# A change to a kernel

A Trainium2 kernel in raw Bass. Each change is traced through the code before it is run; then its result is given, and at the end why.

## The inputs

The reference program's inputs, by name, type and shape:

~~~text
L0_attn_x: float32 [4, 256, 256]
L0_attn_q_kernel: float32 [16, 256, 128]
L0_attn_kv_kernel: float32 [2, 8, 256, 128]
L0_attn_out_kernel: float32 [16, 128, 256]
L0_attn_q_norm_scale: float32 [128]
L0_attn_k_norm_scale: float32 [128]
L0_ffn_w_gate: float32 [256, 1024]
L0_ffn_w_up: float32 [256, 1024]
L0_ffn_w_down: float32 [1024, 256]
L1_attn_W_K: float32 [16, 128, 256]
L1_attn_W_Q: float32 [16, 128, 256]
L1_attn_W_V: float32 [16, 128, 256]
L1_attn_W_O: float32 [256, 2048]
L1_ffn_W1: float32 [1024, 256]
L1_ffn_W2: float32 [256, 1024]
L1_ffn_W3: float32 [1024, 256]
~~~

## The kernel

This version passes the check below. Parts that the changes do not touch are left out, as marked.

~~~python
from contextlib import ExitStack
import concourse.bass as bass
from concourse import mybir
F32 = mybir.dt.float32
F32R = mybir.dt.float32r
BF16 = mybir.dt.bfloat16
U8, U16 = mybir.dt.uint8, mybir.dt.uint16
ALU = mybir.AluOpType
ACT = mybir.ActivationFunctionType
P = 128
D = 256
NC = D // P
TOK = 1024
TILES = TOK // P
DH = 128
PAIRS = 8
UNITS = 8 * PAIRS
# ... lines 18 to 22 left out
HIGH = 3.0e38
MASKED = -1.0e30
WA = (1024, 1536)
# ... lines 26 to 38 stand in the diff
WARM_UP = (11, 2, 3)
HI_HI, HI_LO, LO_HI = (0, 0), (0, 1), (1, 0)
PASSES = (HI_HI, HI_LO, LO_HI)
def live(it, c):
    return it is not None or 0 <= c < UNITS
def need(eng, sem, it, c, per=1):
    if it is not None:
        eng.wait_ge(sem, it * (LOOP_STEP * per) + max(c, 1))
    elif c > 0:
        eng.wait_ge(sem, c)
def need_pairs(eng, sem, it, c, per_pair):
    if it is not None:
        eng.wait_ge(sem, it * (2 * per_pair) + c)
# ... lines 52 to 60 stand in the diff
            return ctx.enter_context(nc.sbuf_tensor(name, shape, dt))
        def sem(name):
            return ctx.enter_context(nc.semaphore(name))
        bank = [ctx.enter_context(nc.psum_tensor(f"bank{i}", [P, 512], F32)) for i in range(8)]
        S_BANK, PJ_BANK, TQ_BANK, PT_BANK, O_BANK, OP_BANK = 0, 2, 4, 5, 6, 7
# ... lines 66 to 69 left out
        a_w = [[sb(f"a_{part}{s}", [P, WA_FFN], F32R) for part in ("hi", "lo")] for s in range(2)]
        b_w = [[sb(f"b_{part}{s}", [P, WB_FFN], F32R) for part in ("hi", "lo")] for s in range(2)]
        with ExitStack() as whole:
# ... lines 73 to 75 left out
            last = sb1("hid_last", [P, 4, 512])
            raw_b = sb1("raw_b", [P, 2, WB_FFN])
# ... lines 78 to 98 left out
        def v_plain(L, slot, t):
            if L == 0:
                return v0[:, slot, t, :]
            return v[:, slot, t // 2 if L == 1 and slot == 0 else t, :]
        enc = [sb("enc_hi", [P, 2, TOK], F32R), sb("enc_lo", [P, 2, TOK], F32R)]
        scores = sb("scores", [P, 2, 384])
        probs = sb("probs", [P, 4, 384])
        probs_t = sb("probs_t", [P, 2, 384])
        blocks = sb("blocks", [P, 2, 384])
        arrived = sb("arrived", [P, 4, 384])
        blank = probs[:, 0, :].bitcast(BF16)
        negmax = sb("negmax", [P, 2, 2])
        rowsum = sb("rowsum", [P, 16, 2])
        rinv = sb("rinv", [P, 16, 2])
# ... lines 113 to 143 left out
        encf = [e[:, :, :].rearrange("p h t -> p (h t)").rearrange("p (j t) -> p j t", j=4) for e in enc]
        w2_a = sb("w2_a", [P, 8, D])
        with ExitStack() as first_layer:
            def sb0(name, shape):
                return first_layer.enter_context(nc.sbuf_tensor(name, shape, F32))
            rot_a = sb0("rot_a", [P, 2, 384])
            rot_b = sb0("rot_b", [P, 2, 384])
            cos_t = sb0("cos_t", [P, 2, 3, DH])
# ... lines 152 to 160 stand in the diff
        w2_b = work[:, 0:8 * D].rearrange("p (a d) -> p a d", d=D)
        s_x = [sem(f"x_loaded{i}") for i in range(5)]
        s_ident, s_rope, s_mask = sem("identity_loaded"), sem("rotation_loaded"), sem("masks_loaded")
        s_scl, s_w2 = sem("scales_loaded"), sem("w2_loaded")
        s_zero, s_half, s_scq = (sem(n) for n in ("zero_set", "half_set", "qscale_made"))
        s_sin, s_cos, s_second = (sem(n) for n in ("sin_made", "cos_made", "second_head_tables"))
        ln = {n: sem("ln_" + n) for n in ("stats", "mv", "ve", "r", "xn", "turned", "hi", "lo")}
        names = ("scores", "max", "exp", "rinv", "pt", "ptev", "pv", "ehi", "elo", "op", "opadd0", "opadd",
                 "proj", "vproj", "qkev", "vev", "sq", "ms", "rp", "rot", "radd", "roped", "tq", "tqev",
                 "a0hi", "a0", "ahi", "a", "bhi", "b", "ptlo", "vlo", "qklo", "tqlo")
        at = [{n: sem(f"L{L}_{n}") for n in names} for L in range(2)]
        raw_as = [[sem(f"L{L}_raw_a{s}") for s in range(2)] for L in range(2)]
        raw_bs = [[sem(f"L{L}_raw_b{s}") for s in range(2)] for L in range(2)]
        fnames = ("whi", "w", "gate", "up", "silu", "h", "abs", "cmp", "hs", "hi", "lo", "whi2", "w2", "down", "xadd")
        ff = [{n: sem(f"F{f}_{n}") for n in fnames} for f in range(2)]
        s_late, s_late_hi, s_late_lo = (sem("late_columns_" + n) for n in ("loaded", "high", "low"))
# ... lines 177 to 185 stand in the diff
            first = [("a9", 1, c, c) for c in range(0, main, 512)]
            ps = first + late[1] if f == 0 else late[0] + late[1] + first
            if f == 1:
                ps += [(f"b{s}", s, c, c) for s in range(2) for c in (0, 512)]
            return ps
        pieces = [ffn_pieces(f) for f in range(2)]
        POOL_PIECES = 2
        def pieces_until(f, last):
            return max(i + 1 for i, p in enumerate(pieces[f]) if p[0] == last)
        def need_pieces(eng, f, last):
            n = pieces_until(f, last)
            if f == 0 and n > POOL_PIECES:
                eng.wait_ge(ff[0]["w2"], n - POOL_PIECES)
            else:
                eng.wait_ge(ff[f]["w"], n)
# ... lines 201 to 205 left out
        def ln_dve_ve(dve, st, t):
            dve.wait_ge(ln["mv"], 8 * st + t + 1)
            nc.vector.tensor_scalar(ln_ve[:, t:t + 1], ln_mv[:, t, 1:2], LN_EPS, None, ALU.add).then_inc(ln["ve"], 1)
# ... lines 209 to 229 left out
        def ln_dve_scale(dve, st, t):
            i = 8 * st + t
            dve.wait_ge(ln["r"], i + 1)
            if i >= 4:
                dve.wait_ge(ln["turned"], i - 3)
            nc.vector.tensor_scalar(xn[:, t % 4, :], x[:, t, :], ln_mv[:, t, 0:1], ln_r[:, t:t + 1],
                                    ALU.subtract, ALU.mult).then_inc(ln["xn"], 1)
        def ln_pe(pe, st, t, bk):
            i = 8 * st + t
            pe.wait_ge(ln["xn"], i + 1)
            for c in range(NC):
                mm = pe.transpose(bank[bk][:, c * P:(c + 1) * P], xn[:, t % 4, c * P:(c + 1) * P], ident)
            mm.then_inc(ln["turned"], 1)
        def ln_act(act, st, t, bk):
            i = 8 * st + t
            act.wait_ge(ln["turned"], i + 1)
            src = bank[bk][:, 0:D].rearrange("p (c t) -> p c t", c=NC)
            nc.scalar.copy(xT[0][:, :, t * P:(t + 1) * P], src).then_inc(ln["hi"], 1)
        def ln_dve_lo(dve, st, t, bk):
            i = 8 * st + t
            dve.wait_ge(ln["hi"], i + 1)
            src = bank[bk][:, 0:D].rearrange("p (c t) -> p c t", c=NC)
            nc.vector.tensor_tensor(xT[1][:, :, t * P:(t + 1) * P], src, xT[0][:, :, t * P:(t + 1) * P].bitcast(F32),
                                    ALU.subtract).then_inc(ln["lo"], 1)
        def v_bank(m):
            return bank[(TQ_BANK, PT_BANK)[m % 2]]
        def output_bank(m):
# ... lines 257 to 262 stand in the diff
                u = c % 8
                b, hh = u // 2, u % 2
                need(pe, s["max"], it, 2 * c - 2, 2)
                lo = it is not None or c >= SPLIT_SCORES
                if L == 0:
                    need(pe, s["tqev"], it, c - hh + 2)
                    if lo:
                        need(pe, s["tqlo"], it, c - hh + 2 - SPLIT_SCORES)
                    q, k = hh, 2
                else:
                    need(pe, s["qkev"], it, c - u + 4 * (b // 2) + 2 * hh + 2)
# ... lines 274 to 276 left out
                ps, ts = bank[S_BANK + c % 2], slice(b * P, (b + 1) * P)
                pe.matmul(ps[:, 0:128], qk1[:, 0, q, ts], qk1[:, 0, k, ts], start=True, stop=True)
                if lo:
                    for i, (l, r) in enumerate(PASSES):
# ... lines 281 to 284 left out
                        mm = pe.matmul(ps[:, 128:384], lhs, rhs, start=i == 0, stop=i == 2)
                else:
                    mm = pe.matmul(ps[:, 128:384], qk1[:, 1, q, ts], qk1[:, :, k, ts], start=True, stop=True)
                mm.then_inc(s["scores"], 1)
        def pe_output(pe, L, it, c):
            s = at[L]
            m = c - 6
            if live(it, m):
                t, slot = m % 8, (m // 8) % 2
                need(pe, s["elo"], it, m - t % 2 + 2)
                if t == 0:
                    need_pairs(pe, s["b"], it, 4 * (m // 8 + 1), 4)
                if m == SECOND_OUTPUT_FROM:
# ... lines 298 to 305 stand in the diff
                        pe.wait_ge(s["vlo"], UNITS // 2)
                    else:
                        pe.wait_ge(s["tqlo"], UNITS - SPLIT_SCORES)
# ... lines 309 to 330 stand in the diff
        def pe_values(pe, L, it, c):
            s = at[L]
            m = c - 3
            if live(it, m):
# ... lines 335 to 354 stand in the diff
            if L == 0:
                m = c + 3
                if live(it, m):
# ... lines 358 to 361 left out
                    for j in range(3):
                        mm = pe.transpose(bank[TQ_BANK][:, j * P:(j + 1) * P], rot_a[:, m % 2, j * P:(j + 1) * P], ident)
                    mm.then_inc(s["tq"], 1)
# ... lines 365 to 367 left out
        def pe_slot(pe, L, it, c):
# ... lines 369 to 379 left out
            if live(it, m):
                t, slot = m % 8, (m // 8) % 2
                if t == 0:
# ... lines 383 to 385 left out
                    else:
                        need_pairs(pe, s["a"], it, 4 * (m // 8), 4)
                if it is None and m < 8 and (L == 1 or m >= 2):
                    ready = m + 1 if L == 0 else 4 * (m // 4 + 1)
                    pe.wait_ge(ln["lo"], 16 * L + ready)
# ... lines 391 to 398 stand in the diff
                    for i, (g, (l, r)) in enumerate(order):
                        if it is None and m < 2 and g == 0:
                            if (l, r) == HI_HI:
                                pe.wait_ge(s["a0hi"], 1)
                            elif (l, r) == HI_LO:
                                pe.wait_ge(s["a0"], 1)
                            elif m == 0:
                                pe_warm_up(pe, WARM_UP[2])
                            pe.wait_ge(ln["lo" if l else "hi"], m + 1)
                        mm = pe.matmul(ps[:, :], xT[l][:, g, t * P:(t + 1) * P], a_w[slot][r][:, g * 512:(g + 1) * 512],
                                       start=i == 0, stop=i == 5)
                else:
# ... lines 411 to 414 left out
                    for i, (g, (l, r)) in enumerate([(g, p) for g in range(NC) for p in PASSES]):
                        mm = pe.matmul(ps[:, :], a_w[slot][l][:, g * 768 + w * P:g * 768 + (w + 1) * P],
                                       xT[r][:, g, half * 512:(half + 1) * 512], start=i == 0, stop=i == 5)
                mm.then_inc(s["proj"], 1)
# ... lines 419 to 423 left out
            if L == 1:
                m = c + 5
                if live(it, m):
                    t, slot = m % 8, (m // 8) % 2
                    if it is None and m < 8:
                        pe.wait_ge(ln["lo"], 16 + 4 * (m // 4 + 1))
                    need(pe, s["vev"], it, m - 1)
                    need_pairs(pe, s["vlo"], it, m // 2, 4)
                    for i, (g, (l, r)) in enumerate([(g, p) for g in range(NC) for p in PASSES]):
                        mm = pe.matmul(v_bank(m)[:, 0:D], xT[l][:, g, t * P:(t + 1) * P],
                                       a_w[slot][r][:, g * 768 + 512:(g + 1) * 768], start=i == 0, stop=i == 5)
                    mm.then_inc(s["vproj"], 1)
            pe_turn_probs(pe, L, it, c)
            pe_values(pe, L, it, c)
# ... lines 438 to 470 stand in the diff
                u = m % 8
                b, hh = u // 2, u % 2
                need(act, s["pv"], it, m + 1)
                need(act, s["op"], it, m - hh - 6)
                nc.scalar.copy(enc[0][:, hh, b * D:(b + 1) * D], bank[O_BANK][:, 0:D]).then_inc(s["ehi"], 1)
        def act_slot(act, L, it, c):
            s = at[L]
# ... lines 478 to 486 stand in the diff
                need(act, s["proj"], it, m + 1)
                if L == 0:
                    need(act, s["ms"], it, m - 1)
                    for a in range(3):
# ... lines 491 to 498 stand in the diff
                    need(act, s["scores"], it, m - t + 4 * half - 4)
                    if it is None and m == 0:
                        act.wait_ge(ff[0]["down"], 8)
                    src = bank[PJ_BANK + m % 2][:, :].rearrange("p (b s d) -> p s b d", b=2, s=2)
                    dst = qk1[:, :, w, half * D:(half + 1) * D].rearrange("p s (b d) -> p s b d", b=2)
                    if it is None and m < SPLIT_SCORES:
                        nc.scalar.copy(dst, src).then_inc(s["qkev"], 1)
                    else:
                        nc.scalar.copy(dst[:, 0, :, :], src[:, 0, :, :])
                        if w % 2 == 0:
                            hi = q_part(0, w // 2)[:, half * D:(half + 1) * D].rearrange("p (b d) -> p b d", b=2)
                            nc.scalar.copy(hi, src[:, 1, :, :]).then_inc(s["qkev"], 1)
                        else:
                            nc.scalar.copy(k_part(0, w // 2, half), bank[PJ_BANK + m % 2][:, :]).then_inc(s["qkev"], 1)
# ... lines 513 to 516 left out
                    need(act, s["pv"], it, m - t % 2 - 14)
                    if it is None and m == 0:
                        act.wait_ge(ff[0]["cmp"], 12)
                    elif it is None and m == 8:
# ... lines 521 to 530 stand in the diff
                if live(it, m):
                    t = m % 8
                    need(act, s["tq"], it, m + 1)
                    need(act, s["scores"], it, m - t % 2 - 6)
                    src = bank[TQ_BANK][:, 0:384].rearrange("p (a t) -> p a t", a=3)
                    ts, odd = slice(t // 2 * P, (t // 2 + 1) * P), t % 2
                    if it is None and m < SPLIT_SCORES:
                        nc.scalar.copy(qk1[:, odd, 0:3, ts], src).then_inc(s["tqev"], 1)
                    else:
                        nc.scalar.copy(k0_parts[:, 0, t * P:(t + 1) * P], src[:, 2, :])
                        if odd:
                            nc.scalar.copy(q_parts[:, 0:2, ts], src[:, 0:2, :]).then_inc(s["tqev"], 1)
                        else:
                            nc.scalar.copy(qk1[:, 0, 0:3, ts], src).then_inc(s["tqev"], 1)
            if L == 0 and it is None and UNITS - 2 <= c < UNITS:
                act_late_hi(act, c - UNITS + 2)
            if c >= TAIL_SLOT:
                act_turned(act, L, it, c - 2)
                if L == 0:
# ... lines 550 to 558 stand in the diff
                                         bias=negmax[:, c % 2, r:r + 1], scale=-1.0,
# ... lines 560 to 577 stand in the diff
                                               op1=ALU.add).then_inc(s["opadd" if hh else "opadd0"], 1)
        def dve_enc_lo(dve, L, it, c):
            s, m = at[L], c - 4
            if live(it, m):
                w = m % 8
                need(dve, s["ehi"], it, m + 1)
                dst = slice((w // 2) * D, (w // 2 + 1) * D)
                nc.vector.tensor_tensor(enc[1][:, w % 2, dst], bank[O_BANK][:, 0:D], enc[0][:, w % 2, dst].bitcast(F32),
                                        ALU.subtract).then_inc(s["elo"], 1)
        def dve_turned_lo(dve, L, it, m):
# ... lines 588 to 602 stand in the diff
                need(dve, s["scores"], it, c + 1)
                need(dve, s["exp"], it, 2 * c - 2, 2)
                if L == 0:
                    need(dve, s["rp"], it, c - c % 2 + 2)
        def dve_maxima(dve, L, it, c):
            s = at[L]
            if live(it, c):
                b, hh = c % 8 // 2, c % 2
                for r, (c0, c1) in enumerate(((0, 128), (128, 384))):
                    scale = rms_r[:, 2 * b + r, hh:hh + 1] if L == 0 else -float(DH) ** -0.5
                    nc.vector.tensor_tensor_reduce(out=scores[:, c % 2, c0:c1], in0=bank[S_BANK + c % 2][:, c0:c1],
                                                   in1=mask[L][:, c0:c1], scale=scale, scalar=HIGH, op0=ALU.add, op1=ALU.min,
                                                   accum_out=negmax[:, c % 2, r:r + 1]).then_inc(s["max"], 1)
        def dve_heads_lo(dve, L, it, c):
            s, m = at[L], c + 2
            if L == 0 and (it is not None or SPLIT_SCORES <= m < UNITS):
                t = m % 8
                ts = slice(t // 2 * P, (t // 2 + 1) * P)
                need(dve, s["tqev"], it, m + 1)
                if t % 2:
                    nc.vector.tensor_tensor(q_parts[:, 2:4, ts], bank[TQ_BANK][:, 0:D].rearrange("p (a t) -> p a t", a=2),
                                            q_parts[:, 0:2, ts].bitcast(F32), ALU.subtract)
                nc.vector.tensor_tensor(k0_parts[:, 1, t * P:(t + 1) * P], bank[TQ_BANK][:, 256:384],
                                        k0_parts[:, 0, t * P:(t + 1) * P].bitcast(F32), ALU.subtract).then_inc(s["tqlo"], 1)
        def dve_slot(dve, L, it, c):
            s = at[L]
            if c < TAIL_SLOT:
                dve_residual(dve, L, it, c, 0)
# ... lines 631 to 636 stand in the diff
                dve_heads_lo(dve, L, it, c)
            else:
# ... lines 639 to 651 left out
            if live(it, m):
                t = m % 8
                if L == 1 and (it is not None or m >= SPLIT_SCORES):
                    need(dve, s["qkev"], it, m + 1)
                    half, w = t // 4, t % 4
                    if w % 2 == 0:
                        cs = slice(half * D, (half + 1) * D)
                        parts = [q_part(i, w // 2)[:, cs].rearrange("p (b d) -> p b d", b=2) for i in range(2)]
                        src = bank[PJ_BANK + m % 2][:, :].rearrange("p (b s d) -> p s b d", b=2, s=2)[:, 1, :, :]
                    else:
                        parts = [k_part(i, w // 2, half) for i in range(2)]
                        src = bank[PJ_BANK + m % 2][:, :]
# ... lines 664 to 671 stand in the diff
                    need(dve, s["tq"], it, m - 1)
                    nc.vector.tensor_tensor(rot_a[:, m % 2, :], ps[:, 0:384],
                                            cos_t[:, t % 2, :, :].rearrange("p a d -> p (a d)"), ALU.mult)
                    if it is None and m < FIRST_MEANS:
                        dve.wait_ge(s["sq"], 3 * m + 3)
                        nc.vector.tensor_tensor(meansq[:, m % 2, :], sumsq[:, m % 2, :], rms_eps[:, :], ALU.add).then_inc(s["ms"], 1)
                    need(dve, s["radd"], it, m - 1)
                    nc.vector.tensor_tensor(
# ... lines 680 to 690 stand in the diff
            nc.gpsimd.tensor_tensor(lo, src, hi.bitcast(F32), ALU.subtract).then_inc(s_lo, 1)
        def pool_slot(pool, L, it, c):
            s = at[L]
            if L == 0:
                m = c + 3
                if live(it, m):
                    t = m % 8
                    if it is not None or m >= FIRST_MEANS:
                        need(pool, s["sq"], it, 3 * m + 3, 3)
                        nc.gpsimd.tensor_tensor(meansq[:, m % 2, :], sumsq[:, m % 2, :], rms_eps[:, :], ALU.add).then_inc(s["ms"], 1)
# ... lines 701 to 704 left out
                    nc.gpsimd.tensor_tensor(rot_a[:, m % 2, :], rot_a[:, m % 2, :], rot_b[:, m % 2, :],
                                            ALU.add).then_inc(s["radd"], 1)
                    need(pool, s["radd"], it, m + 1)
                    need(pool, s["rp"], it, m + 1)
                    nc.gpsimd.tensor_tensor(rot_a[:, m % 2, 256:384], rot_a[:, m % 2, 256:384],
                                            rms_r[:, t, 2:3].broadcast_to([P, DH]), ALU.mult).then_inc(s["roped"], 1)
            m = c + 5
            second = L == 1 and it is None and -2 <= c < 2
            if second or (it is not None or 8 <= m < 64) and m % 2 == 0:
                pair, part = (1, c + 2) if second else (m // 8 + 1, m % 8 // 2)
                w, slot = WA[L] // 4, pair % 2
# ... lines 716 to 730 left out
            if c in FIRST_B if first else (it is not None or -8 <= m < 56) and m % 2 == 0:
                pair, part = (0, FIRST_B.index(c) + 1) if first else (m // 8 + 1, m % 8 // 2)
                pool_b(pool, L, it, pair, part)
        def pool_b(pool, L, it, pair, part):
            s = at[L]
            w, slot = WB // 4, pair % 2
# ... lines 737 to 753 left out
        def pe_gate_up(pe, f, k, tiles=range(4)):
# ... lines 755 to 757 left out
            for j in tiles:
# ... lines 759 to 778 left out
                elif i == 0:
                    pe.wait_ge(L["max"], 2 * UNITS)
                    if f == 1:
                        pe.wait_ge(s_hadev, 4)
# ... lines 783 to 789 stand in the diff
                for up in range(2):
                    ps = bank[2 * r + up]
                    for q, (g, (l, rr)) in enumerate([(g, p) for g in range(NC) for p in PASSES]):
                        c0 = g * HID + up * 512 + j * P
                        mm = pe.matmul(ps[:, :], a_w[t][l][:, c0:c0 + P], xT[rr][:, g, th * 512:(th + 1) * 512],
                                       start=q == 0, stop=q == 5)
                    mm.then_inc(s["up" if up else "gate"], 1)
                turns = (((), (4,), (5,), (6,), (7,)) if f == 0 else ((4,), (5, 6), (7,), ()))
                if i < len(turns):
                    for tile in turns[i]:
                        if tile == 4:
                            pe.wait_ge(L["elo"], UNITS)
                        elif tile == 5:
                            pe.wait_ge(L["opadd"], UNITS)
# ... lines 804 to 806 left out
        def pe_gate_up_part(pe, half):
            s, cs = ff[0], slice(half * D, (half + 1) * D)
            pe.wait_ge(ln["lo"], 8 + 2 * (half + 1))
            for up in range(2):
                for q, (g, (l, rr)) in enumerate([(g, p) for g in range(NC) for p in PASSES]):
                    c0 = g * HID + up * 512
                    mm = pe.matmul(bank[up][:, cs], a_w[0][l][:, c0:c0 + P], xT[rr][:, g, cs], start=q == 0, stop=q == 5)
# ... lines 814 to 838 left out
        def pe_down(pe, f, k, tiles=range(4)):
            s, L = ff[f], at[f]
            t = k % 2
            for tt in tiles:
# ... lines 843 to 857 left out
                if f == 0:
                    for j in range(4):
                        mm = pe.matmul(bank[6 + d % 2][:, 0:D], hidden(0, k, j)[:, tt * P:(tt + 1) * P],
# ... lines 861 to 868 left out
        def pe_last_down0(pe, tt):
# ... lines 870 to 872 left out
            for j in range(4):
                if tt == 0:
                    pe.wait_ge(ff[0]["hs"], 12 + j + 1)
                mm = pe.matmul(down_bank(0, 12 + tt)[:, 0:D], hidden(0, 3, j)[:, tt * P:(tt + 1) * P],
                               raw_b[:, 1, j * D:(j + 1) * D], start=j == 0, stop=j == 3)
            mm.then_inc(ff[0]["down"], 1)
        def pe_last_down1(pe):
# ... lines 880 to 882 left out
            for j in range(4):
                pe.wait_ge(s["hi"], 12 + j + 1)
                pe.wait_ge(s["lo"], 12 + j + 1)
                for tt in range(4):
                    for q, (l, r) in enumerate(PASSES):
                        mm = pe.matmul(down_bank(1, 12 + tt)[:, 0:D], encf[l][:, j, tt * P:(tt + 1) * P],
# ... lines 889 to 939 left out
        def act_drain0(act):
            for t in range(4):
                act_slot(act, 0, None, UNITS + t)
# ... lines 943 to 948 stand in the diff
                    act_late_hi(act, 3)
            act_piece_hi(act, 0, 0)
# ... lines 951 to 959 left out
        def act_hi(act, k, tiles=range(4)):
# ... lines 961 to 964 left out
            for j in tiles:
                act.wait_ge(ff[1]["h"], 4 * k + j + 1)
                nc.scalar.copy(encf[0][:, j, :], hid[:, k % 2, j, :]).then_inc(ff[1]["hi"], 1)
# ... lines 968 to 1263 left out
        def pool_head(c):
# ... lines 1265 to 1270 left out
            if 3 <= c <= 8:
                n = c - 3
                src, dst = ((w2_a, w2_b), (w2_b, w2_a))[n // 2 % 2]
# ... lines 1274 to 1284 left out
        def _(sp):
# ... lines 1286 to 1292 left out
            for i, (t0, t1) in enumerate(((4, 6), (6, 8))):
                sp.dma_start(x[:, t0:t1, :], x_v(t0, t1)).then_inc(s_x[3 + i], 16)
            sp.dma_start(cst[:, 768:1536], consts[:, 768:1536]).then_inc(s_mask, 16)
            sp.dma_start(had, consts[:, 128:256]).then_inc(s_had, 16)
            def load_a(L, it, pair, part):
                s, slot = at[L], pair % 2
                if part == 0:
                    if L == 1 and it is None and pair == 1:
                        need_pieces(sp, 0, "a9")
                    if it is None and pair == 2:
                        sp.wait_ge(s["a0"], 1 if L == 0 else 4)
                    else:
                        need_pairs(sp, s["a"], it, 4 * (pair - 2), 4)
                n = pair if it is None else it * 2 + pair
                w = WA[L] // A_PARTS[L]
                cs = slice(part * w, (part + 1) * w)
                sp.dma_start(raw_a[:, slot, cs], wa[L][n][:, cs]).then_inc(raw_as[L][slot], 16)
            def load_b(L, it, pair):
                s, slot = at[L], pair % 2
                n = pair if it is None else it * 2 + pair
                if L == 1 and it is None and pair < 2:
                    sp.wait_ge(ff[0]["down"], 12 + 4 * pair)
                need_pairs(sp, s["b"], it, 4 * (pair - 1), 4)
                sp.dma_start(raw_b[:, slot, 0:WB], wb[L][n]).then_inc(raw_bs[L][slot], 16)
            def load_late(L):
                late = (WA_FFN - WA[L]) // 512
# ... lines 1319 to 1356 stand in the diff
            for pair in range(2):
                load_b(1, None, pair)
            sp.wait_ge(ff[0]["down"], 16)
# ... lines 1360 to 1366 stand in the diff
            sp.dma_start(o_v[:, 0:4, :], x[:, 0:4, :]).then_inc(s_out, 16)
            for t in range(4, 8):
                sp.wait_ge(ff[1]["xadd"], 8 + t + 1)
                sp.dma_start(o_v[:, t, :], x[:, t, :]).then_inc(s_out, 16)
            sp.wait_ge(s_out, 5 * 16)
        @block.gpsimd
        def _(pool):
            nc.gpsimd.memset(zero[:, :], 0.0).then_inc(s_zero, 1)
            nc.gpsimd.memset(neg_half[:, :], -0.5).then_inc(s_half, 1)
            nc.gpsimd.memset(rms_eps[:, :], RMS_EPS).then_inc(s_half, 1)
            pool.wait_ge(s_zero, 1)
# ... lines 1378 to 1401 left out
        @block.scalar
        def _(act):
# ... lines 1404 to 1410 stand in the diff
                ln_act(act, 0, t, 4 + t)
            for L in range(2):
                def head(c):
                    if L == 0 and c == -4:
                        act.wait_ge(s_cos, 2)
                        nc.scalar.copy(cos_t[:, :, 1, :], cos_t[:, :, 0, :]).then_inc(s_second, 1)
                        act.wait_ge(s_sin, 2)
                        nc.scalar.copy(sin_t[:, :, 1, :], sin_t[:, :, 0, :]).then_inc(s_second, 1)
# ... lines 1419 to 1421 left out
                    if L == 0 and -2 <= c < 2:
# ... lines 1423 to 1425 left out
                        nc.scalar.copy(a_w[1][0][:, cs], raw_a[:, 1, cs]).then_inc(at[0]["ahi"], 1)
# ... lines 1427 to 1628 left out
    w2t = a["L1_ffn_W2"].T.reshape(8, P, D).transpose(1, 0, 2).reshape(P, -1)
# ... lines 1630 to 1641 left out
    shuffle = nc.dram_tensor("shuffle", (4, 3, P, P), F32, kind="Internal").ap()
# ... lines 1643 to 1646 left out
~~~

## The check

Each version is built for the chip and then run in the instruction-level simulator with its race detector on. The run must end, and the outputs must be finite and agree with the reference within bounds. A version can fail by a data race, a semaphore race, a deadlock, NaN or inf, wrong values, a read of memory that it has not written, or a refusal by the build. The simulator fills memory that was never written with NaN and refuses most reads of bytes that still belong to an earlier tile. The race detector takes semaphore waits and drains, with what follows from them, as order. Queue order serves between TensorE's matmuls and transposes, except in the row-tile case below; on another engine it does not order a compute instruction's write after an earlier compute instruction's read, whatever the distance. It also counts as data races, when nothing orders them, two engines on one PSUM bank and 32-partition quadrant, reads included; two matmuls from different row tiles of one tiling mode into one bank and quadrant; and two Pool instructions in which different Q7 cores both read or both write the same 16 partitions, the cores being counted from each operand's start partition. A wait on an engine's compute instruction covers its earlier compute instructions. Most reads of SBUF or PSUM bytes last written under another tensor's name are refused, padding included.

## Change 1, to the kernel above

~~~diff
--- before.py
+++ after.py
@@ -26,13 +26,13 @@
 WA_FFN = 2048
 WB = 512
 WB_FFN = 1024
-FIRST_SLOT, LOOP_FROM, LOOP_STEP, LOOPS, LAST_SLOT = -5, (11, 9), 16, 3, 70
+FIRST_SLOT, LOOP_FROM, LOOP_STEP, LOOPS, LAST_SLOT = -5, (9, 9), 16, 3, 70
 FIRST_TAIL = UNITS - 8 + 7
 TAIL_SLOT = UNITS - 4
 SECOND_OUTPUT_FROM, SECOND_OUTPUT_TQ = UNITS - 10, UNITS - 6
-FIRST_SPLIT, SPLIT_VALUES = (8, 0), UNITS - 8
+SPLIT_VALUES = UNITS - 8
 SPLIT_SCORES = 8
-MOVED = UNITS - 7
+MOVED = (UNITS - 8, UNITS - 7)
 A_PARTS = (1, 4)
 FIRST_MEANS = LOOP_FROM[0] + 3
 FIRST_B = (1, 2, 4)
@@ -52,9 +52,11 @@
     elif c > 0:
         eng.wait_ge(sem, c)
 def moved(L, it, m):
-    return L == 1 and (it is not None or m < MOVED)
+    return it is not None or m < MOVED[L]
+def normalized(L, it, m):
+    return L == 0 and moved(L, it, m)
 def in_parts(L, it, m):
-    return it is not None or FIRST_SPLIT[L] <= m < SPLIT_VALUES
+    return L == 1 and (it is not None or m < SPLIT_VALUES)
 def build(nc, x_in, wa, wax, wb, wdown0, w2t, consts, scales, shuffle, out):
     with ExitStack() as ctx:
         def sb(name, shape, dt=F32):
@@ -152,9 +154,7 @@
             sin_t = sb0("sin_t", [P, 2, 3, DH])
         v_early = sb("v_early", [P, 2, 2, 512], F32R)
         turned = [turned0, sb("turned1", [P, 2, 2, 256], F32R)]
-        def v_part(L, part, slot, e):
-            if L == 0:
-                return b_w[slot][part][:, WB + e * DH:WB + (e + 1) * DH]
+        def v_part(part, slot, e):
             if e < 2:
                 return v_early[:, slot, part, e * D:(e + 1) * D]
             return b_w[slot][part][:, WB + (e - 2) * D:WB + (e - 1) * D]
@@ -177,9 +177,10 @@
         s_bf, s_hadmm, s_hadev = (sem(n) for n in ("butterfly", "had_product", "w2_made"))
         s_blank, s_had = sem("blank_set"), sem("hadamard_loaded")
         s_out = sem("stored")
-        s_blocks = sem("L1_blocks")
-        s_sent = [sem(f"L1_blocks_sent{i}") for i in range(2)]
-        s_arrived = [sem(f"L1_turned_arrived{i}") for i in range(2)]
+        s_norm, s_scaled = sem("L0_norms"), sem("L0_probs_scaled")
+        s_blocks = [sem(f"L{L}_blocks") for L in range(2)]
+        s_sent = [[sem(f"L{L}_blocks_sent{i}") for i in range(2)] for L in range(2)]
+        s_arrived = [[sem(f"L{L}_turned_arrived{i}") for i in range(2)] for L in range(2)]
         def ffn_pieces(f):
             rest, main = WA_FFN - WA[f], WA[f]
             late = [[(f"x{s}", s, main + c, c) for c in range(0, rest, 512)] for s in range(2)]
@@ -257,6 +258,8 @@
             if m < SECOND_OUTPUT_FROM or m % 2:
                 return bank[OP_BANK]
             return bank[TQ_BANK if m >= SECOND_OUTPUT_TQ else PJ_BANK]
+        def one_output(m):
+            return slice(m % 2 * D, (m % 2 + 1) * D)
         def pe_scores(pe, L, it, c):
             s = at[L]
             if live(it, c):
@@ -298,8 +301,6 @@
                     pe.wait_ge(s["rot" if L == 0 else "qkev"], UNITS - 1)
                     if L == 1:
                         pe.wait_ge(s["qklo"], UNITS - 1 - SPLIT_SCORES)
-                    if L == 0:
-                        pe.wait_ge(s["vlo"], (UNITS - FIRST_SPLIT[0]) // 2)
                 elif m == SECOND_OUTPUT_TQ:
                     pe.wait_ge(s["tqev" if L == 0 else "vev"], UNITS)
                     if L == 1:
@@ -309,22 +310,23 @@
                 elif m > SECOND_OUTPUT_FROM:
                     pe.wait_ge(s["opadd"], m - 1)
                 else:
-                    need(pe, s["opadd"], it, m)
+                    need(pe, s["opadd"], it, m - 1 if L == 0 else m)
+                one = normalized(L, it, m)
                 for h in range(2):
                     for i, (l, r) in enumerate(PASSES):
-                        mm = pe.matmul(output_bank(m)[:, h * D:(h + 1) * D], enc[l][:, h, t * P:(t + 1) * P],
-                                       b_w[slot][r][:, h * D:(h + 1) * D], start=i == 0, stop=i == 2)
+                        cols = one_output(m) if one else slice(h * D, (h + 1) * D)
+                        mm = pe.matmul(output_bank(m)[:, cols], enc[l][:, h, t * P:(t + 1) * P],
+                                       b_w[slot][r][:, h * D:(h + 1) * D], start=i == 0 and not (one and h),
+                                       stop=i == 2 and not (one and h == 0))
                 mm.then_inc(s["op"], 1)
         def pe_turn_probs(pe, L, it, c):
             s = at[L]
             m = c - 2
             if live(it, m) and not moved(L, it, m):
-                if L == 1 and m == MOVED:
+                if L == 1 and m == MOVED[1]:
                     pe.wait_ge(s["vev"], UNITS)
                 need(pe, s["exp"], it, 2 * m + 2, 2)
-                need(pe, s["ptev"], it, m)
-                if L == 0 and (it is not None or m > FIRST_SPLIT[L]):
-                    need(pe, s["ptlo"], it, (m if it is not None else min(m, SPLIT_VALUES)) - FIRST_SPLIT[L])
+                need(pe, s["ptev"], it, m - (MOVED[0] if L == 0 else 0))
                 for j in range(3):
                     mm = pe.transpose(bank[PT_BANK][:, j * P:(j + 1) * P], probs[:, m % 4, j * P:(j + 1) * P], ident)
                 mm.then_inc(s["pt"], 1)
@@ -335,20 +337,25 @@
                 u = m % 8
                 b, hh = u // 2, u % 2
                 vc = 0 if L == 0 else hh * DH
-                need(pe, s["ptev"], it, m + 1)
+                if normalized(L, it, m):
+                    need_turned(pe, L, it, m)
+                else:
+                    need(pe, s["ptev"], it, m + 1 - (MOVED[0] if L == 0 else 0))
                 need(pe, s["vev"], it, m - hh + 2)
                 need(pe, s["elo"], it, m)
+                there = arrived[:, m % 4, :] if moved(L, it, m) else probs_t[:, m % 2, :]
                 if in_parts(L, it, m):
-                    need(pe, s["ptlo"], it, m + 1 - FIRST_SPLIT[L])
-                    need_pairs(pe, s["vlo"], it, (m - hh + 2 - FIRST_SPLIT[L]) // 2, 4)
+                    need(pe, s["ptlo"], it, m + 1)
+                    need_pairs(pe, s["vlo"], it, (m - hh + 2) // 2, 4)
                     for i, (l, r) in enumerate(PASSES):
-                        pe.matmul(bank[O_BANK][:, 0:256], v_part(L, l, m // 8 % 2, b)[:, vc:vc + DH], turned[L][:, r, m % 2, :],
+                        pe.matmul(bank[O_BANK][:, 0:256], v_part(l, m // 8 % 2, b)[:, vc:vc + DH], turned[L][:, r, m % 2, :],
                                   start=i == 0, stop=False, skip_group_check=True)
                 else:
-                    pe.matmul(bank[O_BANK][:, 0:256], v_plain(L, m // 8 % 2, 2 * b)[:, vc:vc + DH], probs_t[:, m % 2, 0:256],
+                    if L == 1:
+                        there = probs_t[:, m % 2, :]
+                    pe.matmul(bank[O_BANK][:, 0:256], v_plain(L, m // 8 % 2, 2 * b)[:, vc:vc + DH], there[:, 0:256],
                               start=True, stop=False, skip_group_check=True)
-                last = arrived[:, m % 4, 256:384] if L == 1 and in_parts(L, it, m) else probs_t[:, m % 2, 256:384]
-                pe.matmul(bank[O_BANK][:, 128:256], v_plain(L, m // 8 % 2, 2 * b + 1)[:, vc:vc + DH], last,
+                pe.matmul(bank[O_BANK][:, 128:256], v_plain(L, m // 8 % 2, 2 * b + 1)[:, vc:vc + DH], there[:, 256:384],
                           start=False, stop=True, skip_group_check=True).then_inc(s["pv"], 1)
         def pe_turn_heads(pe, L, it, c):
             s = at[L]
@@ -391,8 +398,6 @@
                 ps = bank[PJ_BANK + m % 2]
                 if L == 0:
                     need(pe, s["rot"], it, m - 1)
-                    if m % 2 == 0 and (it is not None or m - 2 >= FIRST_SPLIT[0]):
-                        need_pairs(pe, s["vlo"], it, (m - FIRST_SPLIT[0]) // 2, 4)
                     order = [(g, p) for g in range(NC) for p in PASSES]
                     if it is None and m < 2:
                         order = [(g, p) for p in ((HI_HI, LO_HI, HI_LO) if m == 0 else PASSES) for g in range(NC)]
@@ -438,33 +443,34 @@
             pe_turn_heads(pe, L, it, c)
             if c == TAIL_SLOT - 1:
                 pe_scores(pe, L, it, TAIL_SLOT)
-        def need_turned(eng, it, m):
-            need(eng, s_arrived[m % 2], it, 32 * (m - m % 2 + 2), 32)
-        def need_sent(eng, it, m):
-            need(eng, s_sent[m % 2], it, 8 * (m - m % 2 + 2), 8)
+        def need_turned(eng, L, it, m):
+            need(eng, s_arrived[L][m % 2], it, 32 * (m - m % 2 + 2), 32)
+        def need_sent(eng, L, it, m):
+            need(eng, s_sent[L][m % 2], it, 8 * (m - m % 2 + 2), 8)
         def act_turned(act, L, it, m):
             s = at[L]
-            if live(it, m):
+            if live(it, m) and not normalized(L, it, m):
                 if moved(L, it, m):
-                    need_turned(act, it, m)
+                    need_turned(act, L, it, m)
                     need(act, s["pv"], it, m - 1)
                     if in_parts(L, it, m):
                         nc.scalar.copy(turned[L][:, 0, m % 2, :], arrived[:, m % 4, 0:256]).then_inc(s["ptev"], 1)
                     else:
                         nc.scalar.copy(probs_t[:, m % 2, :], arrived[:, m % 4, :]).then_inc(s["ptev"], 1)
                     return
-                need(act, s["pt"], it, m + 1 - (MOVED if L == 1 else 0))
+                need(act, s["pt"], it, m + 1 - MOVED[L])
                 need(act, s["pv"], it, m - 1)
-                if in_parts(L, it, m):
-                    nc.scalar.copy(turned[L][:, 0, m % 2, :], bank[PT_BANK][:, 0:256])
-                    nc.scalar.copy(probs_t[:, m % 2, 256:384], bank[PT_BANK][:, 256:384]).then_inc(s["ptev"], 1)
-                else:
-                    nc.scalar.copy(probs_t[:, m % 2, :], bank[PT_BANK][:, 0:384]).then_inc(s["ptev"], 1)
-        def act_send_blocks(act, it, c):
-            if live(it, c) and moved(1, it, c):
-                need(act, s_blocks, it, c + 1)
-                act.dma_start(shuffle[c % 4].rearrange("k p i -> p k i"),
-                              blocks[:, c % 2, :].rearrange("p (k i) -> p k i", k=3)).then_inc(s_sent[c % 2], 16)
+                nc.scalar.copy(probs_t[:, m % 2, :], bank[PT_BANK][:, 0:384]).then_inc(s["ptev"], 1)
+        def send_blocks(eng, L, it, c):
+            if live(it, c) and moved(L, it, c):
+                need(eng, s_blocks[L], it, c + 1)
+                eng.dma_start(shuffle[c % 4].rearrange("k p i -> p k i"),
+                              blocks[:, c % 2, :].rearrange("p (k i) -> p k i", k=3)).then_inc(s_sent[L][c % 2], 16)
+        def act_scale(act, it, m):
+            if live(it, m) and moved(0, it, m):
+                need(act, s_norm, it, m + 1)
+                nc.scalar.mul(probs[:, m % 4, 0:128], probs[:, m % 4, 0:128], rinv[:, m % 16, 0:1])
+                nc.scalar.mul(probs[:, m % 4, 128:384], probs[:, m % 4, 128:384], rinv[:, m % 16, 1:2]).then_inc(s_scaled, 1)
         def act_encoded(act, L, it, m):
             s = at[L]
             if live(it, m):
@@ -478,9 +484,11 @@
             if c <= TAIL_SLOT:
                 act_turned(act, L, it, c - 3)
             if L == 1:
-                act_send_blocks(act, it, c - 1)
+                send_blocks(act, 1, it, c - 1)
             if c <= TAIL_SLOT or L == 1:
                 act_encoded(act, L, it, c - 4)
+            if L == 0:
+                act_scale(act, it, c - 1)
             m = c + 4
             if live(it, m):
                 t = m % 8
@@ -491,8 +499,6 @@
                         nc.scalar.activation(gate[:, m % 2, a * DH:(a + 1) * DH], bank[PJ_BANK + m % 2][:, a * DH:(a + 1) * DH], ACT.Square,
                                              scale=float(DH) ** -0.5, accum_out=sumsq[:, m % 2, a:a + 1]).then_inc(s["sq"], 1)
                     need(act, s["pv"], it, m - t % 2 - 14)
-                    if t % 2 == 0 and (it is not None or m >= FIRST_SPLIT[0]):
-                        nc.scalar.copy(v_part(0, 0, m // 8 % 2, t // 2), bank[PJ_BANK + m % 2][:, 384:512])
                     nc.scalar.copy(v0[:, m // 8 % 2, t, :], bank[PJ_BANK + m % 2][:, 384:512]).then_inc(s["vev"], 1)
                 else:
                     half, w = t // 4, t % 4
@@ -521,10 +527,10 @@
                         act.wait_ge(ff[0]["down"], 12)
                     src = v_bank(m)[:, 0:D]
                     if t % 2 == 0 and m // 8 % 2 == 0:
-                        nc.scalar.copy(v_part(1, 0, m // 8 % 2, t // 2), src).then_inc(s["vev"], 1)
+                        nc.scalar.copy(v_part(0, m // 8 % 2, t // 2), src).then_inc(s["vev"], 1)
                     else:
                         if t % 2 == 0:
-                            nc.scalar.copy(v_part(1, 0, m // 8 % 2, t // 2), src)
+                            nc.scalar.copy(v_part(0, m // 8 % 2, t // 2), src)
                         nc.scalar.copy(v_plain(1, m // 8 % 2, t), src).then_inc(s["vev"], 1)
             if L == 0:
                 m = c + 2
@@ -550,9 +556,9 @@
                     act_encoded(act, L, it, c - 3)
             if live(it, c):
                 if moved(L, it, c - 4):
-                    need(act, s_blocks, it, c - 3)
+                    need(act, s_blocks[L], it, c - 3)
                 else:
-                    need(act, s["pt"], it, c - 3 - (MOVED if L == 1 else 0))
+                    need(act, s["pt"], it, c - 3 - MOVED[L])
                 for r, (c0, c1) in enumerate(((0, 128), (128, 384))):
                     need(act, s["max"], it, 2 * c + 1 + r, 2)
                     nc.scalar.activation(probs[:, c % 4, c0:c1], scores[:, c % 2, c0:c1], ACT.Exp,
@@ -560,18 +566,24 @@
                                          accum_out=rowsum[:, c % 16, r:r + 1]).then_inc(s["exp"], 1)
         def dve_rinv(dve, L, it, c):
             s, m = at[L], c - 2
-            if live(it, m) and m % 2 == 0:
+            if live(it, m) and m % 2 == 0 and not normalized(L, it, m):
                 need(dve, s["exp"], it, 2 * m + 4, 2)
                 u = m % 16
                 nc.vector.reciprocal(rinv[:, u:u + 2, :], rowsum[:, u:u + 2, :]).then_inc(s["rinv"], 1)
         def dve_residual(dve, L, it, c, hh):
             s, m = at[L], c - 7
             if live(it, m):
+                if normalized(L, it, m):
+                    if hh == 0:
+                        need(dve, s["op"], it, m + 1)
+                        nc.vector.tensor_tensor(x[:, m % 8, :], output_bank(m)[:, one_output(m)], x[:, m % 8, :],
+                                                ALU.add).then_inc(s["opadd"], 1)
+                    return
                 if hh == 0:
                     need(dve, s["op"], it, m + 1)
-                    need_pairs(dve, s["rinv"], it, m // 2 + 1, 4)
+                    need_pairs(dve, s["rinv"], it, m // 2 + 1 - (MOVED[0] // 2 if L == 0 else 0), 4)
                 else:
-                    need(dve, s["opadd0"], it, m + 1)
+                    need(dve, s["opadd0"], it, m + 1 - (MOVED[0] if L == 0 else 0))
                 u, r = (m - m % 2 + hh) % 16, m % 2
                 nc.vector.scalar_tensor_tensor(out=x[:, m % 8, :], in0=output_bank(m)[:, hh * D:(hh + 1) * D],
                                                scalar=rinv[:, u, r:r + 1], in1=x[:, m % 8, :], op0=ALU.mult,
@@ -588,15 +600,21 @@
             s = at[L]
             if live(it, m) and in_parts(L, it, m):
                 need(dve, s["ptev"], it, m + 1)
-                src = arrived[:, m % 4, 0:256] if L == 1 else bank[PT_BANK][:, 0:256]
-                nc.vector.tensor_tensor(turned[L][:, 1, m % 2, :], src, turned[L][:, 0, m % 2, :].bitcast(F32),
+                nc.vector.tensor_tensor(turned[L][:, 1, m % 2, :], arrived[:, m % 4, 0:256], turned[L][:, 0, m % 2, :].bitcast(F32),
                                         ALU.subtract).then_inc(s["ptlo"], 1)
-        def dve_blocks(dve, it, c):
-            if live(it, c) and moved(1, it, c):
-                need(dve, at[1]["exp"], it, 2 * c + 2, 2)
+        def dve_blocks(dve, L, it, c):
+            if live(it, c) and moved(L, it, c):
+                if L == 0:
+                    need(dve, s_scaled, it, c + 1)
+                else:
+                    need(dve, at[1]["exp"], it, 2 * c + 2, 2)
                 if it is not None or c >= 2:
-                    need_sent(dve, it, c - 2)
-                nc.vector.transpose(blocks[:, c % 2, :], probs[:, c % 4, :]).then_inc(s_blocks, 1)
+                    need_sent(dve, L, it, c - 2)
+                nc.vector.transpose(blocks[:, c % 2, :], probs[:, c % 4, :]).then_inc(s_blocks[L], 1)
+        def dve_norm(dve, it, c):
+            if live(it, c) and moved(0, it, c):
+                need(dve, at[0]["exp"], it, 2 * c + 2, 2)
+                nc.vector.reciprocal(rinv[:, c % 16, :], rowsum[:, c % 16, :]).then_inc(s_norm, 1)
         def dve_scores_wait(dve, L, it, c):
             s = at[L]
             if live(it, c):
@@ -631,6 +649,8 @@
                 dve_rinv(dve, L, it, c)
                 dve_residual(dve, L, it, c, 1)
                 dve_turned_lo(dve, L, it, c - 3)
+                if L == 0:
+                    dve_blocks(dve, 0, it, c - 1)
                 dve_scores_wait(dve, L, it, c)
                 dve_enc_lo(dve, L, it, c)
                 dve_maxima(dve, L, it, c)
@@ -664,8 +684,8 @@
                     nc.vector.tensor_tensor(parts[1], src, parts[0].bitcast(F32), ALU.subtract).then_inc(s["qklo"], 1)
                 if L == 1 and t % 2 == 0:
                     need(dve, s["vev"], it, m + 1)
-                    nc.vector.tensor_tensor(v_part(1, 1, m // 8 % 2, t // 2), v_bank(m)[:, 0:D],
-                                            v_part(1, 0, m // 8 % 2, t // 2).bitcast(F32), ALU.subtract).then_inc(s["vlo"], 1)
+                    nc.vector.tensor_tensor(v_part(1, m // 8 % 2, t // 2), v_bank(m)[:, 0:D],
+                                            v_part(0, m // 8 % 2, t // 2).bitcast(F32), ALU.subtract).then_inc(s["vlo"], 1)
                 if L == 0:
                     ps = bank[PJ_BANK + m % 2]
                     need(dve, s["vev"], it, m + 1)
@@ -680,11 +700,10 @@
                         rot_b[:, m % 2, :].rearrange("p (a h d) -> p a h d", a=3, h=2),
                         ps[:, 0:384].rearrange("p (a h d) -> p a h d", a=3, h=2)[:, :, ::-1, :],
                         sin_t[:, t % 2, :, :].rearrange("p a (h d) -> p a h d", h=2), ALU.mult).then_inc(s["rot"], 1)
-                    if t % 2 == 0 and (it is not None or m >= FIRST_SPLIT[0]):
-                        nc.vector.tensor_tensor(v_part(0, 1, m // 8 % 2, t // 2), ps[:, 384:512],
-                                                v_part(0, 0, m // 8 % 2, t // 2).bitcast(F32), ALU.subtract).then_inc(s["vlo"], 1)
-            if L == 1:
-                dve_blocks(dve, it, c)
+            if L == 0:
+                dve_norm(dve, it, c)
+            else:
+                dve_blocks(dve, 1, it, c)
         def split(hi, lo, src, eng, s_hi, wait, s_lo):
             nc.gpsimd.tensor_tensor(hi, src, zero[:, 0:1].broadcast_to(list(src.shape)), ALU.add).then_inc(s_hi, 1)
             wait()
@@ -783,7 +802,7 @@
                 elif i == 1:
                     pe.wait_ge(L["rot" if f == 0 else "qkev"], UNITS)
                 else:
-                    pe.wait_ge(L["ptev"], UNITS)
+                    pe.wait_ge(L["ptev"], UNITS - (MOVED[0] if f == 0 else 0))
                     pe.wait_ge(ln["lo"], base + 4)
                     if f == 0:
                         pe.wait_ge(L["opadd"], UNITS - 1)
@@ -943,6 +962,7 @@
                 if t == 0:
                     act_late_hi(act, 2)
                 elif t == 2:
+                    act.wait_ge(s_zero, 1)
                     act_function_ahead(act, ACT.Silu)
                 ln_act(act, 1, t, PJ_BANK + t % 2)
                 if t == 1:
@@ -1319,38 +1339,42 @@
                 for h in range(2):
                     sp.dma_start(hid_last[:, late * h:late * (h + 1), :].rearrange("p j t -> p (j t)"),
                                  wax[L][h]).then_inc(s_late, 16)
-            load_a(0, None, 1, 0)
-            load_b(0, None, 1)
-            for pair in range(2, 4):
-                load_a(0, None, pair, 0)
-                load_b(0, None, pair)
-            load_late(0)
-            with sp.Fori(0, 2) as it:
-                for pair in range(4, 6):
-                    load_a(0, it, pair, 0)
-                    load_b(0, it, pair)
-            sp.dma_start(w2_a[:, :, :].rearrange("p a d -> p (a d)"), w2t).then_inc(s_w2, 16)
-            load_a(0, None, 8, 0)
-            load_a(0, None, 9, 0)
-            for h in range(2):
-                sp.wait_ge(at[0]["b"], 28 + 4 * h)
-                sp.dma_start(raw_b[:, h, :], wdown0[h]).then_inc(raw_bs[0][h], 16)
-            def fetch_turned(c):
-                need_sent(sp, None, c)
+            def fetch_turned(L, c):
+                need_sent(sp, L, None, c)
                 if c >= 2:
-                    need_turned(sp, None, c - 2)
-                need(sp, at[1]["pv"], None, c - 3)
+                    need_turned(sp, L, None, c - 2)
+                need(sp, at[L]["pv"], None, c - 3)
                 for b in range(4):
                     rows = slice(32 * b, 32 * (b + 1))
                     sp.dma_start(arrived[rows, c % 4, :].rearrange("j (r i) -> j r i", r=12),
                                  shuffle[c % 4][:, :, rows].rearrange("k (a j) i -> j (k a) i", a=4)
-                                 ).then_inc(s_arrived[c % 2], 16)
+                                 ).then_inc(s_arrived[L][c % 2], 16)
             def sp_slot(c):
-                fetch_turned(c)
+                fetch_turned(1, c)
                 if c % 8 in (4, 5, 6, 7) and c >= 4 and c // 8 + 3 < PAIRS + 2:
                     load_a(1, None, c // 8 + 3, c % 4)
                 if c % 8 == 7 and c < LAST_SLOT and c // 8 + 2 < PAIRS:
                     load_b(1, None, c // 8 + 2)
+            def sp_slot0(c):
+                if c < MOVED[0]:
+                    send_blocks(sp, 0, None, c)
+                if c >= 1:
+                    fetch_turned(0, c - 1)
+                if c % 8 == 4 and c // 8 + 3 < PAIRS + 2:
+                    load_a(0, None, c // 8 + 3, 0)
+                if c % 8 == 7 and c // 8 + 2 < PAIRS:
+                    load_b(0, None, c // 8 + 2)
+            load_a(0, None, 1, 0)
+            load_b(0, None, 1)
+            load_a(0, None, 2, 0)
+            for c in range(MOVED[0] + 1):
+                sp_slot0(c)
+                if c == 20:
+                    load_late(0)
+            sp.dma_start(w2_a[:, :, :].rearrange("p a d -> p (a d)"), w2t).then_inc(s_w2, 16)
+            for h in range(2):
+                sp.wait_ge(at[0]["b"], 28 + 4 * h)
+                sp.dma_start(raw_b[:, h, :], wdown0[h]).then_inc(raw_bs[0][h], 16)
             for pair in range(2):
                 for part in range(A_PARTS[1]):
                     load_a(1, None, pair, part)
@@ -1360,7 +1384,7 @@
             load_late(1)
             for part in range(A_PARTS[1]):
                 load_a(1, None, 2, part)
-            for c in range(MOVED):
+            for c in range(MOVED[1]):
                 sp_slot(c)
             o_v = out.rearrange("(t p) d -> p t d", p=P)
             sp.wait_ge(ff[1]["xadd"], 8)
@@ -1404,7 +1428,6 @@
             act.dma_start(ident, consts[:, 0:128]).then_inc(s_ident, 16)
             act.dma_start(raw_a[:, 0, 0:WA[0]], wa[0][0]).then_inc(raw_as[0][0], 16)
             act.dma_start(cst[:, 256:768], consts[:, 256:768]).then_inc(s_rope, 16)
-            act.wait_ge(s_zero, 1)
             act.wait_ge(raw_as[0][0], 16)
             nc.scalar.copy(a_w[0][0][:, 0:WA[0]], raw_a[:, 0, 0:WA[0]]).then_inc(at[0]["a0hi"], 1)
             for t in range(2):
~~~

### Trace

1. Hunks in order.
   - Constants: `LOOP_FROM` (11, 9) to (9, 9); `MOVED` becomes (56, 57); `FIRST_SPLIT` goes.
   - `moved`, `normalized`, `in_parts`: layer 0 units below 56 are moved and normalized, and layer 0 has no split values.
   - `v_part` loses its layer argument.
   - `s_norm`, `s_scaled` are new; `s_blocks`, `s_sent`, `s_arrived` become per layer.
   - `one_output` picks a half bank; `pe_output` accumulates both heads there and waits `opadd` to m - 1 for layer 0.
   - `pe_turn_probs`, `pe_values`: offsets by `MOVED[0]`; layer 0 reads `arrived`.
   - `pe_slot`: the `vlo` wait goes.
   - `act_turned`, `send_blocks`, `act_scale`: probs scaled in place.
   - `act_slot`: V split copies go; the exp guard is per layer.
   - `dve_rinv`, `dve_residual`, `dve_blocks`, `dve_norm`: one residual per normalized unit.
   - FFN waits: `ptev` target reduced by 56.
   - ACT wait on `s_zero` moves to `act_drain0`.
   - SP: layer 0 is unrolled, with sends and fetches.

2. Loop bounds. Layer 0 loop slots run 9..56 (9 + 3·16 = 57). In the loop `moved` is true for any index. `act_scale(c - 1)` and `dve_blocks(c - 1)` reach 55, and `pe_values` 53. `dve_norm(dve, L0, c)` reaches 56, one past `MOVED[0]` - 1. Does the extra norm hurt? It writes `rinv[:, 8, :]` and lifts `s_norm` to 57; `act_scale` waits at most 56. At slot 58 `dve_rinv` writes `rinv[:, 8:10, :]` with the same value for unit 56, after `need(dve, s["exp"], it, 2 * m + 4, 2)` = 116. Exp 57 needs the maxima of 57, which DVE issued after the extra norm, so the two writes are ordered.

3. Scaling chain, unit 0. Exp raises `exp` to 2; `dve_norm` waits for 2 and raises `s_norm` to 1; in slot 1 ACT waits for 1 and scales `probs[:, 0]`; `s_scaled` reaches 1, and DVE in slot 1 transposes into `blocks[:, 0]`. Unit 4 overwrites `probs[:, 0]` only after `s_blocks[0]` ≥ 1 (c - 3 = 1). Unit 16 overwrites `rowsum[:, 0]` long after ACT has waited on the norm. Each of these pairs is held by a semaphore. Scaling the probabilities removes the later multiply by `rinv`, so the plain add in `dve_residual` is right.

4. Shuffle DRAM and `arrived`. For c = 4, SP sends into `shuffle[0]`; its earlier reader is fetch 0. In slot 3 SP issued `fetch_turned(0, 2)`, which waits `need_turned(..., 0)` = 32·2 = 64, the four transfers of unit 0. That closes the reuse. `blocks[:, 0]` is rewritten for c = 2 after `need_sent(0)` = 16. `arrived[:, 0]` is refilled for c = 4 after `pv` ≥ 1. The last send is 55 and the last fetch 55 (`range(57)`). All 128 rows and 384 columns are filled before `need_turned(pe, ...)` passes.

5. SP progress. `load_a` pair 3 at slot 4 waits `a` ≥ 4, which is pair 1; pair 9 comes at slot 52. `load_b` pair 2 at slot 7 waits `b` ≥ 4, pair 0, whose parts use slots up to 4 (`FIRST_B`). Pair 7 at slot 47 waits 24. No cycle shows in the printed lines, though the body of `pool_b` is left out.

6. Offsets at the seam. Unit 56 is the first turned on PE: `pt` wait 56 + 1 - 56 = 1, `ptev` in `pe_values` 1, and the FFN target 64 - 56 = 8. `rinv` counts 4 for pairs 56..62, and the residual wait is 56//2 + 1 - 28 = 1. `opadd0` for unit 56 waits 1. These counts agree.

7. `s_zero` on ACT. Printed ACT lines before the drain do not name `zero`; `act_function_ahead` itself is left out, and the wait now stands in front of it. Nothing printed shows an earlier read.

8. `pe_output`, the weakened wait. PE writes `output_bank(m)[:, cols]`, which is bank 7 for every m below 54, half m % 2. The only wait on the residual is `need(pe, s["opadd"], it, m - 1 if L == 0 else m)`. `opadd` now rises once per unit in `dve_residual`. Take m = 20: PE waits `opadd` ≥ 19, so residuals 0..18 are done. Residual 19 reads `output_bank(19)[:, 256:512]`, also bank 7, all four quadrants. Its bytes differ from unit 20's columns 0:256, but the Trainium skill's page on PSUM counts a TensorE write and a VectorE read in one bank and quadrant as a collision even at disjoint columns. Clearing the `has_written` bits with `start` is harmless here, since unit 19's group is finished.

9. Does another PE wait order residual 19 before output 20? Output 20 is in PE slot 26, residual 19 opens DVE slot 26.
   - `elo` in `pe_output`: 20 - 0 + 2 = 22, the low part of unit 21, DVE slot 25. Earlier than residual 19.
   - `pe_scores(26)`: `max` 50 covers maxima 24; `tqlo` 20 covers heads through unit 27, DVE slot 25.
   - `pe_values` of slot 26 waits `elo` ≥ 23, unit 22, DVE slot 26 after the residual. That would order it, but `pe_turn_probs`, `pe_values` and `pe_turn_heads` close `pe_slot` with no `pe_output` after them, so that wait comes later.
   - `pe_values` of slot 25 waits `elo` ≥ 22, DVE slot 25: too early.
   - The projection's `rot` wait reaches DVE slot 25 if DVE handles unit c + 4; that index and the place of the `pe_output` call are in left-out lines.
   
   On the printed waits nothing orders the pair. The other direction fails too: residual 19 waits `op` ≥ 20, outputs 0..19, and says nothing about output 20.

10. Tail. Units 54 and up alternate OP_BANK with PJ_BANK or TQ_BANK, so there the m - 1 wait leaves different banks. In the body both parities share bank 7, which is the difference.

11. Weighing. The scaling, shuffle, counts and SP order close. The half-bank scheme leaves PE writing bank 7 for unit m while DVE may read bank 7 for unit m - 1, from m = 1 on. A race detector that goes by bank and quadrant should report it, before any value is compared. The reservation is an unseen wait ahead of `pe_output`. The forecast is a data race by PSUM bank conflict.

Verdict before the run: it fails with a data race (chance of passing: 21 in 100).

### Result

The version failed with a data race.

~~~text
PsumBankConflict: PSUM bank conflict (core 0): PE WRITE(bank7) and the earlier DVE READ(bank7) both use PSUM bank 7, partitions 0-31, and nothing orders them: the earlier instruction is DVE instruction #125 and engine PE is only synchronized with DVE instructions through #123.
Prior Instruction I-3956 : DVE TensorTensor wait:S[L0_op]>=1 out=[dt.float32@x_set:[[2048, 128], [1, 256]]] in=[dt.float32@bank7_set:[[512, 128], [1, 256]], dt.float32@x_set:[[2048, 128], [1, 256]]] op=AluOpType.add  update:S[L0_opadd]++1
Current Instruction I-6149 :  PE Matmult wait:S[L0_elo]>=2 out=[dt.float32@bank7_set+256:[[512, 128], [1, 256]]] in=[dt.float32r@b_hi0_set:[[1024, 128], [1, 256]], dt.float32r@enc_hi_set+128:[[2048, 128], [1, 128]]] start_tensor_calc=True stop_tensor_calc=False tile_size=(128, 128) tile_position=(0, 0) 
~~~

## Trying a fix

Steps 8 and 9 found this fault. The message shows it at m = 1: DVE's add for unit 0 reads bank7, while PE's matmul at bank7+256 has waited only for `L0_elo` >= 2. PE is synchronized through DVE #123, the add is #125. PE must wait for `opadd` >= m.

~~~diff
--- before.py
+++ after.py
@@ -311,5 +311,5 @@
                     pe.wait_ge(s["opadd"], m - 1)
                 else:
-                    need(pe, s["opadd"], it, m - 1 if L == 0 else m)
+                    need(pe, s["opadd"], it, m)
                 one = normalized(L, it, m)
                 for h in range(2):
~~~

With `opadd` >= m, residual m - 1 has left bank 7 before output m starts; the residual waits only for `op` >= m, so no cycle forms. From unit 55 on, m - 1 suffices because neighbours use different banks. The half banks, scaling and shuffle stay. The remaining risk is a second fault the early stop hid: the moved `s_zero` wait, the unrolled loads on SP, or the seam at unit 56. The printed counts agree there. Chance of passing: 82 in 100.

The patched version passed the check.

The run confirms that waiting for `opadd` >= m removes the conflict and that nothing else in this version fails the check; it was not run on a chip. The patch cures the fault. It takes back one line of the change, so output m may no longer overlap residual m - 1; half banks, scaling and shuffle stay. Giving neighbouring units different banks in `output_bank` would be another place to mend; it would need a bank that is free of its other uses at that time.

## Why change 1 failed

The rule that decides, in the message and on the Trainium skill's PSUM page, is bank × quadrant: disjoint columns do not separate engines. In the first kernel the full `m` wait protected the single bank. The weakened wait names no count at all for unit 1: its target is 0 and `it` is None, so `need` emits nothing.

That page reports an error status and wrong reads when such accesses overlap, so the results on a chip can be wrong; whether these two overlap there was not run.

The trace in hindsight. Step 8 decided it, and step 10 rightly set the tail apart. The example of step 8, m = 20 in the loop, is a later instance than the reported m = 1, which step 11 does cover ("from m = 1 on").

Step 9 left the `rot` wait and the place of the `pe_output` call open; the result settles that for units 0 and 1 no unseen wait orders the pair. Steps 5 and 7 rested partly on left-out code (`pool_b`, `act_function_ahead`). The patched version keeps the shuffle, the counts and the moved `s_zero` wait, so no fault there is shown by that check.

To carry over. When a PSUM hand-back wait is loosened by one unit because consecutive units use different columns, check that they also use different banks or quadrants, or that another wait orders the two accesses. Work out the first unit's wait target, since outside the loop `need` emits no wait at all for a target of 0.
